# A change to a kernel

A Trainium2 kernel in Tile. Each change is traced through the code before it is run; then its result is given, and at the end why.

## The inputs

From the reference program:

~~~python
kernel_name = 'mk_sandwich_d2_jaxref_r4_96a8b0'
~~~

The reference program's inputs, by name, type and shape:

~~~text
L0_attn_x: float32 [2, 2048, 256]
L0_attn_w_attn: float32 [768, 256]
L0_attn_w_proj: float32 [256, 256]
L0_ffn_gate_w: float32 [8, 256]
L0_ffn_w1: float32 [8, 256, 704]
L0_ffn_w2: float32 [8, 704, 256]
L0_ffn_w3: float32 [8, 256, 704]
L0_ffn_sw1: float32 [256, 384]
L0_ffn_sw2: float32 [384, 256]
L0_ffn_sw3: float32 [256, 384]
L1_attn_Wq: float32 [256, 256]
L1_attn_Wk: float32 [256, 256]
L1_attn_Wv: float32 [256, 256]
L1_attn_Wo: float32 [256, 256]
L1_attn_G1: float32 [256, 16]
L1_attn_G2: float32 [16, 256]
L1_attn_gamma: float32 [256]
L1_attn_beta: float32 [256]
L1_attn_theta: float32 [16, 1, 16]
L1_ffn_wf: float32 [256, 256]
L1_ffn_uf: float32 [256, 256]
L1_ffn_bf: float32 [256]
L1_ffn_wi: float32 [256, 256]
L1_ffn_ui: float32 [256, 256]
L1_ffn_bi: float32 [256]
L1_ffn_wc: float32 [256, 256]
L1_ffn_uc: float32 [256, 256]
L1_ffn_bc: float32 [256]
L1_ffn_wo: float32 [256, 256]
L1_ffn_uo: float32 [256, 256]
L1_ffn_bo: float32 [256]
L1_ffn_in_c: float32 [256]
~~~

## The kernel

This version passes the check below. Parts that the changes do not touch are left out, as marked.

~~~python
import math
from contextlib import ExitStack
import concourse.bass as bass
import concourse.tile as tile
from concourse import mybir
from concourse._compat import with_exitstack
from concourse.masks import make_identity
F32 = mybir.dt.float32
I32 = mybir.dt.int32
AF = mybir.ActivationFunctionType
ALU = mybir.AluOpType
AX = mybir.AxisListType
PSUM = bass.MemoryType.PSUM
P = 128
D = 256
# ... lines 16 to 19 left out
HID = 704
# ... lines 21 to 87 left out
        if tick in fillers:
            gens.append(fillers[tick])
        interleave(gens)
def flow(items, order, pieces):
    last = max(lag for _, lag in order)
    for tick in range(len(items) + last):
        for name, lag in order:
            if 0 <= tick - lag < len(items):
                yield name, tick - lag
                pieces[name](items[tick - lag])
def pieces_of(pieces):
    def put(*index):
        def named(fn):
            if not index:
                pieces[fn.__name__] = fn
            for i in index:
                pieces[f"{fn.__name__}{i}"] = lambda it, i=i: fn(it, i)
            return fn
        return named
    return put
@with_exitstack
def kernel_body(
    ctx: ExitStack,
    tc: tile.TileContext,
    x, wqkvT, wprojT, gateT, w1, w2, w3, sw1, sw2, sw3,
    wq, wk, wv, wo, g1, g2, gamma, beta, theta,
    wfT, ufT, bf, wiT, uiT, bi, wcT, ucT, bc, woT, uoT, bo, in_c,
    out,
):
    nc = tc.nc
    const = ctx.enter_context(tc.tile_pool(name="const", bufs=1))
    xpool = ctx.enter_context(tc.tile_pool(name="xres", bufs=1))
    wpool = ctx.enter_context(tc.tile_pool(name="wts", bufs=2))
    small = ctx.enter_context(tc.tile_pool(name="small", bufs=8))
    xs = []
    for u in range(NU):
        xu = xpool.tile([P, 2, D], F32, name=f"x{u}")
        xs.append(xu)
    def load_x(u):
        nc.sync.dma_start(
            out=xs[u],
            in_=x[u * 256 : (u + 1) * 256, :].rearrange("(t p) d -> p t d", p=P),
        )
    ident = const.tile([P, P], F32, name="ident")
    make_identity(nc, ident)
    nhalf = const.tile([P, 8], F32, name="nhalf")
    nc.gpsimd.memset(nhalf, -0.5)
    pidx = const.tile([P, 1], I32, name="pidx")
    nc.gpsimd.iota(pidx, pattern=[[0, 1]], base=0, channel_multiplier=1)
    pbit = const.tile([P, 1], I32, name="pbit")
    nc.vector.tensor_scalar(pbit, pidx, 16, None, ALU.bitwise_and)
    odd = const.tile([P, 1], F32, name="odd")
    even = const.tile([P, 1], F32, name="even")
    nc.vector.tensor_scalar(odd, pbit, 1.0 / 16.0, None, ALU.mult)
    nc.vector.tensor_scalar(even, pbit, -1.0 / 16.0, 1.0, ALU.mult, ALU.add)
    def ln_stats(srcs, nm, eps=EPS, act=False):
        n = len(srcs)
        mv = small.tile([P, n, 2], F32, name=f"mv_{nm}", tag="mv")
        for i, s in enumerate(srcs):
            st = small.tile([P, 6], F32, name=f"st_{nm}_{i}", tag="st")
            nc.vector.bn_stats(st, s)
            nc.vector.bn_aggr(mv[:, i, :], st)
        ve = small.tile([P, n], F32, name=f"ve_{nm}", tag="ve")
        nc.vector.tensor_scalar(ve, mv[:, :, 1], eps, None, ALU.add)
        rs = small.tile([P, n], F32, name=f"rs_{nm}", tag="rs")
        nc.gpsimd.tensor_tensor(rs, ve, nhalf[:, :n], ALU.pow)
        nm_rs = None
        if act:
            nm_rs = small.tile([P, n], F32, name=f"nr_{nm}", tag="nr")
            nc.vector.scalar_tensor_tensor(
                nm_rs, mv[:, :, 0], -1.0, rs, ALU.mult, ALU.mult
            )
        return mv, rs, nm_rs
    def ln_apply(dst, src, stats, i):
        mv, rs, nm_rs = stats
        if nm_rs is not None:
            nc.scalar.activation(
                dst, src, AF.Identity, bias=nm_rs[:, i : i + 1], scale=rs[:, i : i + 1]
            )
        else:
            nc.vector.tensor_scalar(
                dst, src, mv[:, i, 0:1], rs[:, i : i + 1], ALU.subtract, ALU.mult
            )
    def load_shared(i):
        wa = wpool.tile([P, 2, 2 * HID], F32, name=f"was{i}", tag="wa")
        wb = wpool.tile([P, 6, D], F32, name=f"wbs{i}", tag="wb")
        nc.sync.dma_start(
            out=wa[:, :, 0:SHID], in_=sw1.rearrange("(k p) f -> p k f", p=P)
        )
        nc.sync.dma_start(
            out=wa[:, :, SHID : 2 * SHID], in_=sw3.rearrange("(k p) f -> p k f", p=P)
        )
        nc.sync.dma_start(
            out=wb[:, 0:3, :], in_=sw2.rearrange("(c p) d -> p c d", p=P)
        )
        return wa, wb
    def load_up(b, ev):
        wa = wpool.tile([P, 2, 2 * HID], F32, name=f"wa{b}", tag="wa")
        w1e = w1[bass.ds(ev, 1)].rearrange("o (k p) f -> p (o k) f", p=P)
        w3e = w3[bass.ds(ev, 1)].rearrange("o (k p) f -> p (o k) f", p=P)
        nc.sync.dma_start(out=wa[:, :, 0:HID], in_=w1e)
        nc.sync.dma_start(out=wa[:, :, HID : HID + 64], in_=w3e[:, :, 640:HID])
        nc.sync.dma_start(out=wa[:, :, HID + 64 : 2 * HID], in_=w3e[:, :, 0:640])
        return wa
    def load_down(b, ev):
        wb = wpool.tile([P, 6, D], F32, name=f"wb{b}", tag="wb")
        w2e = w2[bass.ds(ev, 1)]
        nc.sync.dma_start(
            out=wb[:, 0:5, :],
            in_=w2e[:, 0:640, :].rearrange("o (c p) d -> p (o c) d", p=P),
        )
        for h in range(2):
            nc.sync.dma_start(
                out=wb[64 * h : 64 * h + 64, 5, :],
                in_=w2e[:, 640:HID, :].rearrange("o p d -> p (o d)"),
            )
        return wb
    dram = ctx.enter_context(tc.tile_pool(name="rows", bufs=1, space=bass.MemoryType.DRAM))
    xg_d = dram.tile([NS, D], F32, name="xg_d")
    yg_d = dram.tile([NL * BS + NM * SS, D], F32, name="yg_d")
    ysh_d = dram.tile([NT * P, D], F32, name="ysh_d")
    th_d = dram.tile([4, 4, 16], F32, name="th_d")
    vec = const.tile([P, 4, 2], F32, name="vec")
    b0 = const.tile([P, 3, 2], F32, name="bias0")
    wts = [const.tile([P, NT], F32, name=f"wt{i}") for i in range(2)]
    slots = [const.tile([P, NT], I32, name=f"slot{i}") for i in range(2)]
    yslots = [const.tile([P, NT], I32, name=f"yslot{i}") for i in range(2)]
    def residual_norm(u, po, nm, pool):
        stats = ln_stats([po[:, 0, :], po[:, 1, :]], nm, act=True)
        for t in range(2):
            on = pool.tile([P, D], F32, name=f"on_{nm}_{t}", tag="on", bufs=2)
            ln_apply(on, po[:, t, :], stats, t)
            nc.gpsimd.tensor_tensor(xs[u][:, t, :], xs[u][:, t, :], on, ALU.add)
    S2 = {u: {} for u in range(NU)}
    pieces = {}
    piece = pieces_of(pieces)
    def norm_pieces(pieces, S2, nm, src, dst, eps=EPS):
        def stats(u):
            mv = small.tile([P, 2, 2], F32, name=f"mv_{nm}{u}", tag="mv")
            for t in range(2):
                st = small.tile([P, 6], F32, name=f"st_{nm}{u}_{t}", tag="st")
                nc.vector.bn_stats(st, src(u)[:, t, :])
                nc.vector.bn_aggr(mv[:, t, :], st)
            ve = small.tile([P, 2], F32, name=f"ve_{nm}{u}", tag="ve")
            nc.vector.tensor_scalar(ve, mv[:, :, 1], eps, None, ALU.add)
            S2[u][nm] = [mv, ve]
        def power(u):
            rs = small.tile([P, 2], F32, name=f"rs_{nm}{u}", tag="rs")
            nc.gpsimd.tensor_tensor(rs, S2[u][nm][1], nhalf[:, :2], ALU.pow)
            S2[u][nm].append(rs)
        def shift(u):
            mv, _, rs = S2[u][nm]
            nr = small.tile([P, 2], F32, name=f"nr_{nm}{u}", tag="nr")
            nc.vector.scalar_tensor_tensor(nr, mv[:, :, 0], -1.0, rs, ALU.mult, ALU.mult)
            S2[u][nm].append(nr)
        def apply(u):
            _, _, rs, nr = S2[u].pop(nm)
            to, of = dst(u), src(u)
            for t in range(2):
                nc.scalar.activation(
                    to[:, t, :], of[:, t, :], AF.Identity,
                    bias=nr[:, t : t + 1], scale=rs[:, t : t + 1],
                )
        for end, fn in (("st", stats), ("pw", power), ("nr", shift), ("ap", apply)):
            pieces[f"{nm}_{end}"] = fn
    @piece()
    def fy(u):
        y = kb.tile([P, 2, D], F32, name=f"k_y{u}", tag="k_y", bufs=3)
        nc.sync.dma_start(
            out=y, in_=ysh_d[u * 256 : (u + 1) * 256, :].rearrange("(t p) d -> p t d", p=P)
        )
        S2[u]["y"] = y
    @piece(0, 1, 2, 3)
    def g(u, n):
        t, i = n // 2, n % 2
        rows = kb.tile([P, D], F32, name=f"k_g{u}_{n}", tag="k_g", bufs=6)
        nc.gpsimd.indirect_dma_start(
            out=rows,
            out_offset=None,
            in_=yg_d[:, :],
            in_offset=bass.IndirectOffsetOnAxis(
                ap=yslots[i][:, 2 * u + t : 2 * u + t + 1], axis=0
            ),
        )
        S2[u]["g", n] = rows
    @piece(0, 1)
    def s(u, t):
        y = S2[u]["y"]
        for i in range(2):
            nc.vector.scalar_tensor_tensor(
                y[:, t, :], S2[u]["g", 2 * t + i], wts[i][:, 2 * u + t : 2 * u + t + 1],
                y[:, t, :], ALU.mult, ALU.add,
            )
    def y_of(u):
        return S2[u]["y"]
    norm_pieces(pieces, S2, "bo", y_of, y_of)
    @piece()
    def bo_ad(u):
        for t in range(2):
            nc.gpsimd.tensor_tensor(xs[u][:, t, :], xs[u][:, t, :], y_of(u)[:, t, :], ALU.add)
    norm_pieces(pieces, S2, "cn", lambda u: xs[u], y_of)
    xrow = const.tile([P, NT, D], F32, name="xrow")
    table = [
        xrow[:, 2 * j : 2 * j + 2, :].rearrange("p a b -> p (a b)") for j in range(NT // 2)
    ]
    xt_stack = ExitStack()
    xtp = xt_stack.enter_context(tc.tile_pool(name="xtp", bufs=1))
    xnT = [xtp.tile([P, 2, 512], F32, name=f"xnT{i}") for i in range(NBLK)]
    lg = xtp.tile([P, NT, E], F32, name="lg")
    picks = [xtp.tile([P, NT, E], F32, name=f"rt_pick{i}") for i in range(2)]
    sfs = [xtp.tile([P, NT], F32, name=f"rt_sf{i}") for i in range(2)]
    moves = xtp.tile([P, 3, E], F32, name="rt_moves")
    region = xtp.tile([P, E], F32, name="region")
    bidx = xtp.tile([P, NL + NX], F32, name="rt_bidx")
    owner = const.tile([P, NB], I32, name="owner")
    row0 = const.tile([P, NB], I32, name="row0")
    n_small = const.tile([P, 1], I32, name="n_small")
    with ExitStack() as ph:
        wp = ph.enter_context(tc.tile_pool(name="a_w", bufs=1, side="right"))
        ab = ph.enter_context(tc.tile_pool(name="a_sb", bufs=2, side="right"))
        ps_mm = ph.enter_context(tc.tile_pool(name="a_mm", bufs=4, space=PSUM))
        ps_s = ph.enter_context(tc.tile_pool(name="a_s", bufs=4, space=PSUM))
        load_x(0)
        wl0 = wpool.tile([P, 2 * 2 * HID], F32, name="wl0", tag="wa")
        w_qkv = wl0[:, 0 : 6 * D].rearrange("p (k f) -> p k f", k=2)
        nc.scalar.dma_start(out=w_qkv, in_=wqkvT.rearrange("(k p) e -> p k e", p=P))
        w_prj = wl0[:, 6 * D : 8 * D].rearrange("p (k f) -> p k f", k=2)
        nc.scalar.dma_start(out=w_prj, in_=wprojT.rearrange("(k p) e -> p k e", p=P))
        w_gate = wl0[:, 8 * D : 8 * D + 2 * E].rearrange("p (k f) -> p k f", k=2)
        nc.scalar.dma_start(out=w_gate, in_=gateT.rearrange("(k p) e -> p k e", p=P))
        for u in range(1, NU):
            load_x(u)
        ws_up, ws_down = load_shared(0)
        vbds = []
        for i in range(3):
            vb = wp.tile([P, 2, 2, 8, 2, 16], F32, name=f"vbd{i}")
            vbds.append(vb)
        nc.vector.memset(vbds[0], 0.0)
        S = {u: {} for u in range(NU)}
        firsts = {}
        first = pieces_of(firsts)
        def rows_of(u):
            return xrow[:, 2 * u : 2 * u + 2, :]
        norm_pieces(firsts, S, "an", lambda u: xs[u], rows_of)
        def turn_unit(src, nm):
            pt = ps_mm.tile([P, 2, 256], F32, name=nm, tag="a_mm")
            for k in range(2):
                for t in range(2):
                    nc.tensor.transpose(
                        pt[:, k, t * P : (t + 1) * P], src[:, t, k * P : (k + 1) * P], ident
                    )
            return pt
        @first()
        def xt(u):
            S[u]["pt"] = turn_unit(rows_of(u), f"a_xt{u}")
        @first()
        def xc(u):
            S[u]["xT"] = ab.tile([P, 2, 256], F32, name=f"a_xT{u}", tag="a_xT")
            nc.scalar.copy(S[u]["xT"], S[u].pop("pt"))
        def project(u, nm, col0):
            pq = ps_mm.tile([P, 2, 256], F32, name=f"a_p{nm}{u}", tag="a_mm")
            for f in range(2):
                c = col0 + f * P
                for k in range(2):
                    nc.tensor.matmul(
                        pq[:, f, :], w_qkv[:, k, c : c + P], S[u]["xT"][:, k, :],
                        start=(k == 0), stop=(k == 1),
                    )
            return pq
        @first()
        def q(u):
            S[u]["pq"] = project(u, "q", 0)
        @first()
        def cq(u):
            S[u]["q"] = ab.tile([P, 2, 256], F32, name=f"a_q{u}", tag="a_q")
            nc.scalar.copy(S[u]["q"], S[u].pop("pq"))
        @first()
        def k(u):
            S[u]["pk"] = project(u, "k", D)
        @first()
        def ck(u):
            kz = ab.tile([P, 2, 2, 256], F32, name=f"a_k{u}", tag="a_k")
            pk = S[u].pop("pk")
            nc.scalar.activation(kz[:, :, 0, :], pk, AF.Copy, scale=even)
            nc.scalar.activation(kz[:, :, 1, :], pk, AF.Copy, scale=odd)
            S[u]["k"] = kz
        @first()
        def v(u):
            pv = ps_mm.tile([P, 2, 8, 2, 16], F32, name=f"a_pv{u}", tag="a_mm")
            for t in range(2):
                for k in range(2):
                    nc.tensor.matmul(
                        pv[:, t].rearrange("p a j d -> p (a j d)"),
                        S[u]["xT"][:, k, t * P : (t + 1) * P], w_qkv[:, k, 2 * D : 3 * D],
                        start=(k == 0), stop=(k == 1),
                    )
            S[u]["pv"] = pv
        @first()
        def cv(u):
            vb, pv = vbds[u % 3], S[u].pop("pv")
            for w in range(2):
                for j in range(2):
                    nc.scalar.copy(
                        vb[j * 64 : j * 64 + 64, :, w, :, j, :],
                        pv[w * 64 : w * 64 + 64, :, :, j, :],
                    )
            S[u]["v"] = vb
        @first()
        def sc(u):
            qT, kz = S[u].pop("q"), S[u].pop("k")
            pss = [
                ps_s.tile([P, 8, 64], F32, name=f"a_s{u}_{g}", tag="a_s") for g in range(4)
            ]
            for t in range(2):
                for w in range(2):
                    tok = slice(t * P + w * 64, t * P + w * 64 + 64)
# ... lines 404 to 522 left out
        def X(u, n):
            b, c = part(u, n)
            to = ps_s.tile([P, 2, 256], F32, name=f"a_sh{b}_{c}", tag="a_s")
            if c < 3:
                for i in range(2):
                    col0 = i * SHID + c * P
                    for k in range(2):
                        nc.tensor.matmul(
                            to[:, i, :], ws_up[:, k, col0 : col0 + P], turned(b)[:, k, :],
                            start=(k == 0), stop=(k == 1),
                        )
            else:
                for t in range(2):
                    for i in range(3):
                        nc.tensor.matmul(
                            to[:, t, :], H[b, i][:, t * P : (t + 1) * P], ws_down[:, i, :],
# ... lines 539 to 568 left out
        before = pconst("rt_before", [P, P])
# ... lines 570 to 691 left out
        def zeros():
# ... lines 693 to 697 left out
            for e in range(E):
                at = nc.values_load(
                    tails[0:1, e : e + 1], engines=[mybir.EngineType.SP],
                    min_val=0, max_val=NS - rows,
                    skip_runtime_bounds_check_because="a count is at most the tokens",
# ... lines 703 to 824 left out
        ):
# ... lines 826 to 834 left out
            for it in TAIL_A:
                name, u = it.split(".")
                firsts[name](int(u))
                if it == "pl.15":
                    was, wbs = [load_up(0, 0)], [load_down(0, 0)]
# ... lines 840 to 843 left out
    def second_weights():
        wl = wpool.tile([P, 2 * 2 * HID], F32, name="wl1", tag="wa")
        wm = wpool.tile([P, 6 * D], F32, name="wl2", tag="wb")
# ... lines 847 to 894 left out
    with ExitStack() as ph:
# ... lines 896 to 929 left out
        def shared_part(u, c, H):
            xt = xnT[u // 2][:, :, (u % 2) * 256 : (u % 2) * 256 + 256]
            if c < 3:
                pg = ps_up.tile([P, 2, BS], F32, name=f"spg{u}_{c}", tag="up")
                for i in range(2):
                    col0 = i * SHID + c * P
                    for k in range(2):
                        nc.tensor.matmul(
                            pg[:, i, :], ws_up[:, k, col0 : col0 + P], xt[:, k, :],
# ... lines 939 to 946 left out
            for t in range(2):
                pd = ps_d.tile([P, 2, D], F32, name=f"spd{u}_{t}", tag="pd")[:, 0, :]
                for i in range(3):
                    nc.tensor.matmul(
                        pd, H[i][:, t * P : (t + 1) * P], ws_down[:, i, :],
# ... lines 952 to 974 left out
        def row_of(b):
            return nc.values_load(
                row0[0:1, b : b + 1], engines=[mybir.EngineType.SP],
                min_val=0, max_val=NS - BS,
                skip_runtime_bounds_check_because="clamped where it is computed",
            )
        def x_rows(b, nt, at=None):
            at = row_of(b) if at is None else at
# ... lines 983 to 1000 left out
        def up(b, nt, wa, xt):
            n = nt * P
            hs = []
            for c in range(5):
                pg = ps_up.tile([P, 2, BS], F32, name=f"pg{b}_{c}", tag="up")
                for i, col0 in enumerate((c * P, HID + 64 + c * P)):
                    for k in range(2):
                        nc.tensor.matmul(
                            pg[:, i, 0:n], wa[:, k, col0 : col0 + P], xt[:, k, 0:n],
                            start=(k == 0), stop=(k == 1),
                        )
                sg = hp.tile([P, BS], F32, name=f"sg{b}_{c}", tag="sg", bufs=3)
                nc.scalar.activation(sg[:, 0:n], pg[:, 0, 0:n], AF.Silu)
                h = hp.tile([P, BS], F32, name=f"h{b}_{c}", tag="h", bufs=10)
                nc.vector.tensor_tensor(h[:, 0:n], sg[:, 0:n], pg[:, 1, 0:n], ALU.mult)
                hs.append(h)
            pg = ps_up.tile([P, BS], F32, name=f"pgt{b}", tag="up")
            for k in range(2):
                nc.tensor.matmul(
                    pg[:, 0:n], wa[:, k, 640:768], xt[:, k, 0:n],
                    start=(k == 0), stop=(k == 1),
                )
            sg = hp.tile([P, BS], F32, name=f"sgt{b}", tag="sg", bufs=3)
            ht = hp.tile([P, P], F32, name=f"ht{b}", tag="ht")
            nc.scalar.copy(sg[0:64, 0:P], pg[64:128, 0:P])
            nc.scalar.activation(ht[0:64, :], pg[0:64, 0:P], AF.Silu)
            nc.vector.tensor_tensor(ht[0:64, :], ht[0:64, :], sg[0:64, 0:P], ALU.mult)
            if nt == 2:
                nc.scalar.activation(sg[64:128, P:BS], pg[0:64, P:BS], AF.Silu)
                nc.vector.tensor_tensor(
                    ht[64:128, :], sg[64:128, P:BS], pg[64:128, P:BS], ALU.mult
                )
            hs.append(ht)
            return hs
        def down(b, nt, wb, hs):
            pds = [
                ps_d.tile([P, 2, D], F32, name=f"pd{b}_{t}", tag="pd")[:, 0, :]
                for t in range(nt)
            ]
            for t in range(nt):
                for c in range(5):
                    nc.tensor.matmul(
                        pds[t], hs[c][:, t * P : (t + 1) * P], wb[:, c, :],
                        start=(c == 0), stop=False,
                    )
            for t in range(nt):
                r = slice(64 * t, 64 * t + 64)
                nc.tensor.matmul(pds[t], hs[5][r, :], wb[r, 5, :], start=False, stop=True)
            yo = hp.tile([P, 2, D], F32, name=f"yo{b}", tag="row", bufs=6)
            for t in range(nt):
                nc.vector.tensor_copy(yo[:, t, :], pds[t])
            r0 = b * BS if b < NL else NL * BS + (b - NL) * SS
            nc.sync.dma_start(
                out=yg_d[r0 : r0 + nt * P, :].rearrange("(t p) d -> p t d", p=P),
                in_=yo[:, 0:nt, :],
            )
        def expert_of(b):
            return nc.values_load(
                owner[0:1, b : b + 1], engines=[mybir.EngineType.SP],
                min_val=0, max_val=E - 1,
                skip_runtime_bounds_check_because="clamped where it is computed",
            )
        line = []
        for i in range(NL):
            line.append((i, 2))
            if i % 8 == 7:
                line.append((NL + i // 8, 1))
        rows = [x_rows(*line[0], 0)]
        H = {}
        for c in range(4):
            shared_part(NSA, c, H)
            next(tables, None)
        for _ in tables:
            pass
        nc.sync.dma_start(
            out=th, in_=th_d.rearrange("f i d -> (f i d)").partition_broadcast(P)
        )
        for i, src in enumerate((bf, bi, bc, in_c)):
            nc.sync.dma_start(out=vec[:, i, :], in_=src)
        xts = [x_cols(*line[0], rows[0])]
        rows.append(x_rows(*line[1]))
        shared_store(NSA - 1)
        pending = None
        for i in range(len(line)):
# ... lines 1085 to 1090 stand in the diff
            if i + 2 < len(line):
                rows.append(x_rows(*line[i + 2]))
            if i + 1 < len(line):
                xts.append(x_cols(*line[i + 1], rows[i + 1]))
            if i < 32:
                angle_piece(i)
            if i == 32:
                place_results()
            if pending is not None:
                down(*pending)
            if i + 1 < len(line):
                wbs.append(load_down(i + 1, ev))
            pending = (*line[i], wbs[i], hs)
        down(*pending)
        manual.close()
        used = nc.values_load(
            n_small[0:1, 0:1], min_val=0, max_val=NM,
            skip_runtime_bounds_check_because="at most all of them are used",
        )
        with tc.If(used > NS_ALWAYS):
            for b in range(NL + NS_ALWAYS, NB):
                ev = expert_of(b)
# ... lines 1113 to 1119 stand in the diff
        def until(name, item=0):
            while todo_next[0] != (name, item):
                todo_next[0] = next(todo)
        def gate_product():
            w_g1 = kview(wl[:, 2560:2592], 2)
            pt = ps_t.tile([16, 2, P], F32, name="g1t", tag="xt")
            for k in range(2):
                nc.tensor.transpose(pt[:, k, :], w_g1[:, k, :], ident)
            g1t = wm[0:16, 0:256].rearrange("p (k f) -> p k f", k=2)
            nc.scalar.copy(g1t, pt)
            pg = ps_t.tile([P, 2, D], F32, name="g12", tag="xt")
            for k in range(2):
                nc.tensor.matmul(
                    pg[:, k, :], g1t[:, k, :], wm[0:16, 512:768], start=True, stop=True
                )
            nc.scalar.copy(kview(wl[:, 1024:2048], 2)[:, :, D : 2 * D], pg)
        todo_next = [next(todo)]
        H = [{}, {}, {}]
        def shared(i, c):
            shared_part(NSD + i, c, H[i])
            if c == 3:
                shared_out(NSD + i, H[i])
        for c in range(4):
            shared(0, c)
        shared(1, 0)
        shared(1, 1)
        until("bo_st")
        shared(1, 2)
        until("bo_nr")
        shared(1, 3)
        gate_product()
        until("bo_ad")
        shared(2, 0)
        until("cn_pw")
        shared(2, 1)
        until("xt")
        shared(2, 2)
        shared(2, 3)
    xt_stack.close()
    w_qk, w_vz, w_o = (
        kview(wl[:, 0:1024], 2), kview(wl[:, 1024:2048], 2), kview(wl[:, 2048:2560], 2)
    )
    gam, bet, bo_b = wm[:, 768:1024], wm[:, 1024:1280], wm[:, 1280:1536]
    fl = wpool.tile([P, 2 * 2 * HID], F32, name="wl3", tag="wa")
    fm = wpool.tile([P, 6 * D], F32, name="wl4", tag="wb")
    w_x = [kview(fl[:, i * 512 : (i + 1) * 512], 2) for i in range(3)]
    w_c = [kview(fl[:, i * 512 : (i + 1) * 512], 2) for i in (3, 4)]
    w_c.append(kview(fm[:, 0:512], 2))
    w_ox = kview(fm[:, 512:1024], 2)
    w_oc = kview(fm[:, 1024:1536], 2)
    for dst, src in zip(
        w_x + w_c + [w_ox, w_oc], (wfT, wiT, wcT, ufT, uiT, ucT, woT, uoT)
    ):
        nc.sync.dma_start(out=dst, in_=src.rearrange("(k p) f -> p k f", p=P))
    with ExitStack() as ph:
        cb = ph.enter_context(tc.tile_pool(name="c_sb", bufs=2))
        ps_mm = ph.enter_context(tc.tile_pool(name="c_mm", bufs=2, space=PSUM))
        ps_e = ph.enter_context(tc.tile_pool(name="c_e", bufs=4, space=PSUM))
        ps_n = ph.enter_context(tc.tile_pool(name="c_n", bufs=1, space=PSUM))
        ps_s = ph.enter_context(tc.tile_pool(name="c_s", bufs=1, space=PSUM))
        states = {0: [], 1: []}
        @piece()
        def xt(u):
            pt = ps_mm.tile([P, 2, 256], F32, name=f"c_xt{u}", tag="c_mm")
            for k in range(2):
                for t in range(2):
                    nc.tensor.transpose(
                        pt[:, k, t * P : (t + 1) * P],
                        S2[u]["y"][:, t, k * P : (k + 1) * P], ident,
                    )
            S2[u].update(pt=pt, kn={}, qT={}, kT={}, et={}, o={})
        @piece()
        def xc(u):
            xT = cb.tile([P, 2, 256], F32, name=f"c_xT{u}", tag="c_xT")
            nc.scalar.copy(xT, S2[u].pop("pt"))
            S2[u]["xT"] = xT
        def project(u, t, nm, w):
            pq = ps_mm.tile([P, 512], F32, name=f"c_p{nm}{u}_{t}", tag="c_mm")
            for k in range(2):
                nc.tensor.matmul(
# ... lines 1200 to 1554 left out
                on = db.tile([P, D], F32, name=f"on_do{u}_{t}", tag="on", bufs=2)
# ... lines 1556 to 1676 left out
~~~

## The check

Each version is built for the chip and then run in the instruction-level simulator with its race detector on. The run must end, and the outputs must be finite and agree with the reference within bounds. A version can fail by a data race, a semaphore race, a deadlock, NaN or inf, wrong values, a read of memory that it has not written, or a refusal by the build. The simulator fills memory that was never written with NaN and refuses most reads of bytes that still belong to an earlier tile. Tile gives a tile its slot at its first write; tiles of one tag take their slots in the order in which the code first writes them, while other ready work may be reordered; a deadlock over slots is found when the kernel is built.

## Change 1, to the kernel above

~~~diff
--- before.py
+++ after.py
@@ -1085,6 +1085,8 @@
             if i + 1 < len(line):
                 ev = expert_of(line[i + 1][0])
                 was.append(load_up(i + 1, ev))
+            else:
+                ws_up, ws_down = load_shared(1)
             hs = up(*line[i], was[i], xts[i])
             if i == 0:
                 shared_out(NSA, H)
@@ -1113,7 +1115,6 @@
                 wa, wb = load_up(b, ev), load_down(b, ev)
                 down(b, 1, wb, up(b, 1, wa, x_cols(b, 1, x_rows(b, 1))))
         manual.enter_context(tc.manual_schedule())
-        ws_up, ws_down = load_shared(1)
         items = [8 * b + p for p in range(8) for b in range(2)]
         todo = flow(items, ORDER_C, pieces)
         wl, wm, kview = second_weights()
~~~

### Trace

1. The diff, hunk by hunk.
 - Hunk 1: in the last trip of `for i in range(len(line))`, a new `else` runs `load_shared(1)`. It allocates one `wa` tile and one `wb` tile (both in `wpool`, bufs=2), starts three DMAs on `nc.sync`, and rebinds `ws_up, ws_down`. This stands before `hs = up(...)` and before `down(*pending)`.
 - Hunk 2: the same call is removed from after the `tc.If` block, just after `manual.enter_context(tc.manual_schedule())`.

2. Names and bytes. `shared_part` reads `ws_up` and `ws_down` from the enclosing body, so a rebinding in that body reaches it. The shared calls before the loop, `shared_part(NSA, c, H)` for c = 0..3, have already taken the old tiles. The next printed calls are `shared(0, c)`, after the If. The DMAs fill wa columns 0 to 2*SHID and wb chunks 0:3, and `shared_part` reads chunks i = 0..2 and columns `i * SHID + c * P`. The same function writes the same ranges as before, so no unwritten range appears. Tile sizes do not change, so no space is added.

3. Slots of `wa`, with L = len(line).
 - First trip, i = 0: was[0] is held, and the old `ws_up` was last read at `shared_part(NSA, 3, H)` or earlier. was[1] takes that slot, then `up(0)` reads was[0].
 - Middle trip, i = 10: was[9] was last read by `up` in trip 9, so was[11] takes its slot before `up` of trip 10.
 - Last trip, i = L-1: was[L-2] was last read in trip L-2. The new shared `wa` takes its slot, while was[L-1] stays for `up`. Every releasing read precedes the new write in code order. This tag closes.

4. Slots of `wb`, first and middle trips. At i = 0 nothing is pending, and `wbs.append(load_down(1, ev))` makes wbs[0], wbs[1] the live pair. At i = 10 the live pair on entry is wbs[9], wbs[10]. `down(*pending)` reads wbs[9], and only then does `load_down(11, ev)` write a new tile into the freed slot. In the middle trips the load always follows the down that frees its slot.

5. Slots of `wb`, last trip, i = L-1. On entry `pending` holds trip L-2 with wbs[L-2], not yet read. wbs[L-1] was loaded at the end of trip L-2 and is read only by the final `down(*pending)` after the loop. Both slots are live. The new `else` writes a third tile: `nc.sync.dma_start(out=wb[:, 0:3, :], ...)`. Its slot can be freed only by the matmuls `wb[:, c, :]` and `wb[r, 5, :]` of `down` for L-2, which stand after both `load_shared(1)` and `up(...)`. Is that a cycle?

6. Test by free order. If other ready work could be moved ahead, the PE could run `up` of L-1 and `down` of L-2: they need was[L-1], xts[L-1], wbs[L-2] and earlier h tiles, whose loads are already in front on the SP queue. The `yo` store comes later on SP, but no read of wbs[L-2] needs it. With free reordering the pure data dependences therefore have no cycle.

7. Test by the order in force. `manual.close()` stands only after the final `down(*pending)`, and `manual.enter_context(tc.manual_schedule())` reopens it after the If. So the loop runs inside a manual schedule, its opening being in lines left out. There the written order is the schedule. At the third `wb` first write no slot is free, and the reads that release one are placed behind it. Taken in that order, the write waits for a release that cannot be reached until the write is placed. This is a slot deadlock, found at the build. Whether the manual schedule orders all engines together or each one alone is not printed; only the second reading escapes.

8. The If block. The shared pair now stays live across `for b in range(NL + NS_ALWAYS, NB)`. Each trip takes one `wa` and one `wb`, and its `up` and `down` finish reading before the next trip's loads in code order. With slots taken from a free pool, the one remaining slot per tag serves. `second_weights` then takes the second slot of each tag, as one shared tile plus one `wl` or `wm`. No additional certain fault arises here.

9. Races. The three DMAs write tracked tiles, so each would wait for the old tile's readers and be waited on by the later matmuls. The DRAM sources are inputs. No new unordered access is seen; an early overwrite of wbs[L-2] is excluded by its slot still being held.

10. Weighing. `wa` closes, `wb` does not: three live tiles on two slots, with the releasing `down(*pending)` written after the third tile's first write, inside the manual schedule. The forecast is a deadlock over a `wb` slot at the build. The remaining doubt is that the manual schedule may let the PE run ahead of the blocked SP load.

Verdict before the run: it deadlocks (chance of passing: 20 in 100).

### Result

The version deadlocked.

~~~text
DeadlockException: Deadlock detected!
Tile wa36_9076 (needed by I-9072, BassTileConditionalBlock from kernel.py::1112) is waiting for a slot of tag 'wa' of pool 'wts' (bufs=2); only 1 of that tag's slots is held (by was1_8978), but this control-flow block can't start until as many are free as its body uses.
If the tiles on a line above must be live at the same time, raise bufs= for their tag or give some of them another tag.
  line 1674, in kernel: with _tile.TileContext(nc) as tc:
~~~

## Trying a fix

The message: wa36_9076, first wa tile of the If block I-9072, waits. One wa slot is held, by was1_8978, and the block cannot start until all slots its body uses are free. The body's `load_up(b, ev)` rotates through both slots of tag wa (bufs=2). The new `load_shared(1)` line runs before the If, but the readers of its tile, `shared(0, c)` onward, stand after it: the If waits on the tile and the tile on the If. Step 8 wrongly let one slot serve. `load_down(b, ev)` puts tag wb in the same position. The repair must keep early shared weights off both tags. Exact-sized tiles in `hp`, with own tags, do that; `hp` likely lasts for this phase only, whereas a larger `wpool` would take space throughout.

~~~diff
--- before.py
+++ after.py
@@ -169,7 +169,8 @@
                 dst, src, mv[:, i, 0:1], rs[:, i : i + 1], ALU.subtract, ALU.mult
             )
-    def load_shared(i):
-        wa = wpool.tile([P, 2, 2 * HID], F32, name=f"was{i}", tag="wa")
-        wb = wpool.tile([P, 6, D], F32, name=f"wbs{i}", tag="wb")
+    def load_shared(i, wa=None, wb=None):
+        if wa is None:
+            wa = wpool.tile([P, 2, 2 * HID], F32, name=f"was{i}", tag="wa")
+            wb = wpool.tile([P, 6, D], F32, name=f"wbs{i}", tag="wb")
         nc.sync.dma_start(
             out=wa[:, :, 0:SHID], in_=sw1.rearrange("(k p) f -> p k f", p=P)
@@ -1087,5 +1088,9 @@
                 was.append(load_up(i + 1, ev))
             else:
-                ws_up, ws_down = load_shared(1)
+                ws_up, ws_down = load_shared(
+                    1,
+                    hp.tile([P, 2, 2 * SHID], F32, name="was1", tag="was", bufs=1),
+                    hp.tile([P, 3, D], F32, name="wbs1", tag="wbs", bufs=1),
+                )
             hs = up(*line[i], was[i], xts[i])
             if i == 0:
~~~

With the shared pair under tags that the If never uses, both wa and wb slots can be free when it starts, and the last trip no longer holds three wb tiles. The three loads fill both new tiles completely. The new cost is 6144 + 3072 = 9216 bytes per partition while `hp` is open; its remaining room rests on lines left out, so an allocation refusal is the main doubt. Chance of passing: 73 in 100.

The patched version was refused by the build.

~~~text
ValueError: Not enough space for pool "b_h" with 41 kb per partition, max_allocated=0 in MemoryType.SB. There was 32.28125 kb per partition left
  Pool allocated at kernel.py:898
  line 1680, in kernel: kernel_body(tc, *args)
~~~

### A second try, on top of the first

The first try's cause was not refuted; its patch fell short, refused for space before scheduling. Pool "b_h" needs 41 kb per partition and 32.28125 kb is left. The two added tiles take 6144 + 3072 = 9216 bytes, 9 kb, so the pool was 32 kb before, with 0.28125 kb to spare. The shared pair can return to tags wa and wb, without added space. The original fault then needs the If to leave one slot of each tag alone. Its body takes two because every trip allocates anew. A single wa and wb tile, allocated in the first trip and refilled later, needs one of each; each refill waits for the earlier trip's readers and writes on its bytes. In the first failing version the message names only wa36_9076, and not the last trip's wb tile, so that tile likely got its slot.

~~~diff
--- before.py
+++ after.py
@@ -169,8 +169,7 @@
                 dst, src, mv[:, i, 0:1], rs[:, i : i + 1], ALU.subtract, ALU.mult
             )
-    def load_shared(i, wa=None, wb=None):
-        if wa is None:
-            wa = wpool.tile([P, 2, 2 * HID], F32, name=f"was{i}", tag="wa")
-            wb = wpool.tile([P, 6, D], F32, name=f"wbs{i}", tag="wb")
+    def load_shared(i):
+        wa = wpool.tile([P, 2, 2 * HID], F32, name=f"was{i}", tag="wa")
+        wb = wpool.tile([P, 6, D], F32, name=f"wbs{i}", tag="wb")
         nc.sync.dma_start(
             out=wa[:, :, 0:SHID], in_=sw1.rearrange("(k p) f -> p k f", p=P)
@@ -183,6 +182,7 @@
         )
         return wa, wb
-    def load_up(b, ev):
-        wa = wpool.tile([P, 2, 2 * HID], F32, name=f"wa{b}", tag="wa")
+    def load_up(b, ev, wa=None):
+        if wa is None:
+            wa = wpool.tile([P, 2, 2 * HID], F32, name=f"wa{b}", tag="wa")
         w1e = w1[bass.ds(ev, 1)].rearrange("o (k p) f -> p (o k) f", p=P)
         w3e = w3[bass.ds(ev, 1)].rearrange("o (k p) f -> p (o k) f", p=P)
@@ -191,6 +191,7 @@
         nc.sync.dma_start(out=wa[:, :, HID + 64 : 2 * HID], in_=w3e[:, :, 0:640])
         return wa
-    def load_down(b, ev):
-        wb = wpool.tile([P, 6, D], F32, name=f"wb{b}", tag="wb")
+    def load_down(b, ev, wb=None):
+        if wb is None:
+            wb = wpool.tile([P, 6, D], F32, name=f"wb{b}", tag="wb")
         w2e = w2[bass.ds(ev, 1)]
         nc.sync.dma_start(
@@ -1088,9 +1089,5 @@
                 was.append(load_up(i + 1, ev))
             else:
-                ws_up, ws_down = load_shared(
-                    1,
-                    hp.tile([P, 2, 2 * SHID], F32, name="was1", tag="was", bufs=1),
-                    hp.tile([P, 3, D], F32, name="wbs1", tag="wbs", bufs=1),
-                )
+                ws_up, ws_down = load_shared(1)
             hs = up(*line[i], was[i], xts[i])
             if i == 0:
@@ -1116,7 +1113,8 @@
         )
         with tc.If(used > NS_ALWAYS):
+            wa = wb = None
             for b in range(NL + NS_ALWAYS, NB):
                 ev = expert_of(b)
-                wa, wb = load_up(b, ev), load_down(b, ev)
+                wa, wb = load_up(b, ev, wa), load_down(b, ev, wb)
                 down(b, 1, wb, up(b, 1, wa, x_cols(b, 1, x_rows(b, 1))))
         manual.enter_context(tc.manual_schedule())
~~~

The shared pair holds one slot of wa and one of wb; the If body now needs only the other of each, so it can start. The space is that of the passing kernel. Refills in the If are ordered behind the previous trip's matmuls, and every byte read is rewritten each trip. The remaining doubt is a second hold that the wa deadlock hid, either in the If or in the weight tiles after it. Chance of passing: 82 in 100.

The patched version passed the check.

The pass confirms that the `If` can start beside an early shared pair, and that the last trip's third `wb` tile gets a slot. It was not run on a chip. The patch cures the fault; inside the `If` it gives up the overlap of a tag's weight load with the previous trip's matmuls that read that tag. Reuse of `wb` was not tested alone. The first try guessed at the room in `hp`, whose pool lines are left out. Its sentence that the repair "must keep early shared weights off both tags" was false: the passing version keeps them on both.

## Why change 1 failed

By the build's message, this conditional block starts only when as many slots of tag `wa` are free as its whole body uses, and the slot that `was1_8978` holds across the block is not among them. Before the change `load_shared(1)` stood after the `If`, so no shared weights crossed it. The first try showed a second limit: a private tile costs bytes in its pool, and this phase had too few left.

On a chip. The build stops while the instructions are being ordered, so no program exists and nothing reaches a chip.

The trace in hindsight. The forecast outcome came true by a wrong cause: step 5 raises the question of a `wb` slot at `down(*pending)` and steps 7 and 10 blame it, while the message names tag `wa` at the conditional block.

Step 8 met the real place and closed it wrongly: "the one remaining slot per tag serves". It serves only once the body allocates a single tile per tag, as in the patched version.

Step 10, "`wa` closes", is false, and so is step 3's "This tag closes", since step 3 counted that tag only within the loop.

Step 7's "This is a slot deadlock" is false; it rests on one reading of how the manual schedule, whose opening is left out, orders the engines. The patched version keeps step 5's three `wb` tiles in the same written order and passes, so that order alone is no deadlock; step 6 found the data dependences free of a cycle.

To carry over. When a tile's first write is moved ahead of a `tc.If` and its readers stay behind it, count the slots of that tag that the body uses across its unrolled trips, add those held across the block, and compare the sum with `bufs`. One slot being reusable from trip to trip is not enough while each trip allocates its own tile.
